# Last diagonal block product moved from stage 1 into stage 2, with the last block's row sums, scaling and halves moved behind the first two stage 2 roundings

A Trainium2 kernel in raw Bass, reviewed for correctness before it was run.

## The reference

~~~python
import numpy as np
import jax
import jax.numpy as jnp
def _softmax(x, axis=-1):
    return jax.nn.softmax(x, axis=axis)
def _gelu(x):
    return jax.nn.gelu(x, approximate=True)
def _silu(x):
    return jax.nn.silu(x)
def _sigmoid(x):
    return jax.nn.sigmoid(x)
def _layernorm(x, axis=-1, eps=1e-5):
    m = jnp.mean(x, axis=axis, keepdims=True)
    v = jnp.var(x, axis=axis, keepdims=True)
    return (x - m) / jnp.sqrt(v + eps)
def _scatter_add(tgt, idx, src, axis=0):
    return tgt.at[idx].add(src)
def _segment_sum(src, seg, n):
    return jax.ops.segment_sum(src, seg, n)
kernel_name = 'mk_adj_resnorm_d1_adj_128_269211'
def setup_inputs(seed: int = 0):
    np.random.seed(seed)
    _w = jnp.asarray
    def _rec_inputs():
        import jax
        import jax.numpy as jnp
        _gk = jax.random.key(seed)
        x = -9.806e-05 + 1 * jax.random.normal(jax.random.fold_in(_gk, 1), (8192, 128), jnp.float32)
        _a = jax.random.bernoulli(jax.random.fold_in(_gk, 2), 0.00390625, (8192, 8192))
        _a = jnp.logical_or(_a, jnp.eye(8192, dtype=bool))
        _af = _a.astype(jnp.float32)
        _af = _af * jax.random.uniform(jax.random.fold_in(_gk, 3), (8192, 8192), jnp.float32, 0.05, 1)
        adj = _af
        return x, adj
    x, adj = _rec_inputs()
    def _L0_gnn_setup():
        import jax, jax.numpy as jnp
        import numpy as np
        def _lap_mul(A, x):
            d = 1.0 / jnp.sqrt(jnp.sum(A, axis=-1))
            return d[:, None] * (A @ (d[:, None] * x))
        key = jax.random.key(seed)
        k1, k2, k3, k4, k5, k6 = jax.random.split(key, 6)
        N, D_IN, D_OUT = (4096, 128, 128)
        x = jax.random.normal(k1, (N, D_IN), dtype=jnp.float32)
        A = jax.random.uniform(k2, (N, N), dtype=jnp.float32)
        s1 = 1.0 / np.sqrt(D_IN)
        W1 = jax.random.uniform(k3, (D_IN, D_OUT), minval=-s1, maxval=s1, dtype=jnp.float32)
        b1 = jax.random.uniform(k4, (D_OUT,), minval=-s1, maxval=s1, dtype=jnp.float32)
        W2 = jax.random.uniform(k5, (D_IN, D_OUT), minval=-s1, maxval=s1, dtype=jnp.float32)
        b2 = jax.random.uniform(k6, (D_OUT,), minval=-s1, maxval=s1, dtype=jnp.float32)
        return {'x': x, 'A': A, 'W1': W1, 'b1': b1, 'W2': W2, 'b2': b2, 'sigma': 1, 'k': 4}
    _L0_gnn_all = _L0_gnn_setup()
    _L0_gnn_in = {k: v for k, v in _L0_gnn_all.items() if k in ('W1', 'b1', 'W2', 'b2', )}
    del _L0_gnn_all
    return {
        "x": x,
        "adj": adj,
        "L0_gnn_W1": _L0_gnn_in["W1"],
        "L0_gnn_b1": _L0_gnn_in["b1"],
        "L0_gnn_W2": _L0_gnn_in["W2"],
        "L0_gnn_b2": _L0_gnn_in["b2"],
    }
def reference(x, adj, L0_gnn_W1, L0_gnn_b1, L0_gnn_W2, L0_gnn_b2):
    import jax
    import jax.numpy as jnp
    def _L0_gnn_ref(x, A, W1, b1, W2, b2, sigma, k):
        import jax, jax.numpy as jnp
        import numpy as np
        def _lap_mul(A, x):
            d = 1.0 / jnp.sqrt(jnp.sum(A, axis=-1))
            return d[:, None] * (A @ (d[:, None] * x))
        z = _lap_mul(A, x) @ W1 + b1
        z = jax.nn.leaky_relu(z, negative_slope=0.1)
        sq = jnp.sum(z * z, axis=-1)
        d2 = sq[:, None] + sq[None, :] - 2.0 * (z @ z.T)
        d2 = jnp.maximum(d2, 0.0)
        S = jnp.sqrt(d2 + 1e-10)
        S = jnp.exp(-S / (2.0 * sigma))
        order = jnp.argsort(-S, axis=-1)
        ranks = jnp.argsort(order, axis=-1)
        S = jnp.where(ranks < k, S, 0.0)
        A2 = S + A
        out = _lap_mul(A2, x) @ W2 + b2
        return out
    x = _layernorm(x + _L0_gnn_ref(x, adj, L0_gnn_W1, L0_gnn_b1, L0_gnn_W2, L0_gnn_b2, 1, 4), axis=-1)
    return x
_drawn_inputs = setup_inputs
def setup_inputs(seed=0):
    import zlib
    import numpy as np
    out = dict(_drawn_inputs(seed))
    spreads = {}
    factors = {}
    for name, (base, spread) in spreads.items():
        noise = np.random.default_rng([zlib.crc32(name.encode()), seed]).standard_normal(out[name].shape)
        drawn = base * np.exp(spread * noise) if base else spread * noise
        out[name] = jnp.asarray(drawn.astype(out[name].dtype))
    for name, factor in factors.items():
        out[name] = (out[name] * factor).astype(out[name].dtype)
    return out
~~~

## The kernel before

This version passed the check below.

Parts that the change does not touch are left out, as marked.

~~~python
import itertools
import numpy as np
import concourse.bass as bass
from concourse import mybir
from contextlib import ExitStack
F32 = mybir.dt.float32
F32R = mybir.dt.float32r
U32 = mybir.dt.uint32
ALU = mybir.AluOpType
ACT = mybir.ActivationFunctionType
AX = mybir.AxisListType.X
N, D, P = 8192, 128, 128
T = N // P
BC = 512
B = N // BC
TB = BC // P
KNN, TOP = 4, 8
GT = 8
G = T // GT
HB = 9
EC = 2 * BC
NE = N // EC
SQH = B // 2
SLOTS_A, SLOTS_B = 14, 4
SLOTS_2, SLOTS_X = 6, 2
SLOTS_Y = {16: 2 * B // 4, 17: 3 * B // 4}
STREAM_END = 12
ORDER_2 = (B - 1, B - 2, 0) + tuple(range(1, B - 2))
PUT_OFF = (B - 2, B - 1)
YB = 7
DEFER = (0, 1, 2, 3, 4, 4, 3, 2, 2, 1, 0, 0, 0, 0, 0, 0)
AHEAD = 3
RAW_T = 6
BY_POOL = 2
LIGHTS, HEAVIES = range(HB), range(HB, B)
LAST = (G - 1) * GT // TB
FIN = (0, 1, 2, 9, 3, 10, 4, 11, 5, 12, 6, 7, 13, 8, 14, 15)
FIN_AT = (27, 33, 39, 46, 52, 58, 65, 71, 77, 84, 90, 96, 103, 109, 116, 129)
SLOT = TB * BC
PT = 2
PIECE = PT * BC
PIECES = GT // PT
RAW, SPLIT = 3, 2
LN_EPS, D2_EPS, SLOPE = 1e-5, 1e-10, 0.1
C_ID, C_WIN = 0, P
WIN = P + 2 * (SQH - 1)
C_E = C_WIN + WIN
C_MASK = C_E + SQH * P
C_ALL = C_MASK + 2
def constants():
    c = np.zeros((P, C_ALL), np.float32)
    c[:, C_ID:C_ID + P] = np.eye(P)
    c[:, C_WIN + 2 * (SQH - 1):C_WIN + 2 * SQH] = -0.5
    for k in range(SQH):
        c[2 * k:2 * k + 2, C_E + k * P:C_E + (k + 1) * P] = 1.0
    c[0::2, C_MASK] = 1.0
    c[1::2, C_MASK + 1] = 1.0
    return c
def held(b):
    return range(b - DEFER[b], b)
def plan_ab():
    loads, products, closed = [], [], {}
    for b in range(B):
        keep = [q for q in range(b + 1, B) if b in held(q)]
        low = list(range(b))
        high = [q for q in range(b + 1, B) if q not in keep]
        order = []
        while low or high:
            more_high = len(high) * (len(order) + 1) > 0 and len(high) >= len(low)
            order.append((high if more_high else low).pop(0))
        order += keep[::-1] + [b]
        loads.append(order)
    for b in range(B):
        on_arrival = [q for q in loads[b] if q < b and not (b in PUT_OFF and q)]
        ahead = sum(q < b - 1 and q in on_arrival for q in loads[b][:AHEAD + 1])
        late = [] if b == 0 else [(b - 1, b - 1)] + [(r, b - 1) for r in reversed(held(b - 1))]
        products.append([(b, q) for q in on_arrival[:ahead]] + late + [(b, q) for q in on_arrival[ahead:]])
    products.append([(B - 1, B - 1)] + [(r, B - 1) for r in held(B - 1)])
    two = [(b, q) for b in ORDER_2 for q in range(1, b) if b in PUT_OFF]
    two += [(b, q) for b in ORDER_2 for q in range(b + 1, B) if b not in held(q)]
    two.sort(key=lambda bq: ORDER_2.index(bq[0]))
    return loads, products, two
def plan_tail():
    quads = [(HB, h) for h in range(LAST)]
    quads += [(b, h) for b in LIGHTS for h in range(LAST, B)]
    quads += [(HB, h) for h in range(LAST, B)]
    quads += [(b, h) for b in HEAVIES[1:] for h in range(B)]
    return quads
def build(nc, x, at, W1, b1, W2, b2, consts, out, xs_dram, xh_dram, xl_dram, acc_dram):
    loads, products, two = plan_ab()
    one = [(b, q) for b in range(B) for q in loads[b]]
    n_one = len(one)
    tail = plan_tail()
    load_at = {bq: n for n, bq in enumerate(one)}
    flat = [bq for part_ in products for bq in part_]
    prod_at = {bq: n + 1 for n, bq in enumerate(flat)}
    closed = {b: max(prod_at[bq] for bq in flat if bq[0] == b) for b in range(B)}
    def left(n):
        b, q = one[n]
        if (b, q) not in prod_at:
            return n + 2
        return n + 3 if q < b else B * (q + 1) + AHEAD + 4
    n_slots = SLOTS_A + SLOTS_X + len(SLOTS_Y)
    slot_of, turn_of, before_of, now = [], [], [], [None] * n_slots
    uses = [0] * n_slots
    def next_slot(n, may):
        def free_at(k):
            if now[k] is None:
                return n_one + SLOTS_B + 1 if SLOTS_A <= k < SLOTS_A + SLOTS_X else -1
            return left(now[k]) if now[k] < n_one else now[k] + 3
        return min((free_at(k), k) for k in may)[1]
    for n in range(n_one + len(two)):
        if n < n_one - STREAM_END:
            k = next_slot(n, [*range(SLOTS_A), *(k for k, b in SLOTS_Y.items() if left(n) <= B * (b + 1))])
        elif n < n_one:
            k = next_slot(n, range(SLOTS_2))
        else:
            k = next_slot(n, [*range(SLOTS_B), *range(SLOTS_A, SLOTS_A + SLOTS_X)])
        slot_of.append(k)
        before_of.append(now[k])
        uses[k] += 1
        turn_of.append(16 * uses[k])
        now[k] = n
    last_in = {}
# ... lines 125 to 127 left out
    with ctx:
# ... lines 129 to 135 left out
        def sem(name):
            return ctx.enter_context(nc.semaphore(name))
# ... lines 138 to 151 left out
        ones = sb("ones", [P, 1])
        rowsum = sb("rowsum", [P, T])
        dsc = sb("dsc", [P, T])
        sq = sb("sq", [P, T])
        d2s = sb("d2s", [P, T])
        sval_t = sb("sval_t", [P, T * KNN])
        tiny = sb("tiny", [P, 5, GT])
        xs = R1[:, 0:N].rearrange("p (t d) -> p t d", d=D)
        cache = sb("cache", [P, SLOTS_A - SLOTS_2, TB, BC], at=top_of["zh"])
# ... lines 161 to 210 left out
        for name, where in (("raw_sq", top_of["sqn"]), ("raw_z", top_of["zl"] + 3 * SLOT * 4),
                            ("raw_ring", top_of["ring"] + 3 * SLOT * 4)):
            raw_t.append(sb(name, [P, TB, BC], at=where)[:, :, :])
        def low_tile(t):
            return xsl[:, t] if t < (G - 2) * GT else xsh[:, t + GT]
        ah_t = [sb(f"ah_t{k}", [P, TB, BC], F32R, at=top_of["ring"] + k * SLOT * 4) for k in range(2)]
        al_t = [sb("al_t0", [P, TB, BC], F32R, at=top_of["ring"] + 2 * SLOT * 4),
# ... lines 218 to 235 left out
        PS = ctx.enter_context(nc.psum_tensor("PS", [P, 8, BC], F32))
# ... lines 237 to 244 left out
        prod1 = sem("prod1")
        sums_read = sem("sums_read")
        root_ok = sem("root_ok")
        xs_ok = sem("xs_ok")
        y_saved = sem("y_saved")
# ... lines 250 to 326 left out
        def newton(link, r, root, y0, a, y1):
# ... lines 328 to 331 left out
            link(nc.vector.tensor_tensor(y1, y0, a, ALU.mult))
        blocks2 = list(ORDER_2)
        ends = list(itertools.accumulate(sum(r == b for r, q in two) for b in blocks2))
        halves = range(1, B)
        last_quad = {}
        def free_of_stage_1(eng, k):
            m = last_in[k]
            eng.wait_ge(rows_added, (B - 1) * (m // B) + max(m % B, 1))
            if one[m] in prod_at:
                eng.wait_ge(prod1, prod_at[one[m]])
        for n, (b, q) in enumerate(two):
            last_quad[b] = n + 1
        CHA, CHN, CHB = 2, 2, 8
# ... lines 345 to 353 left out
        def wait_rest(eng, u):
            if place_of[u] < BY_POOL:
                eng.wait_ge(al_pool, place_of[u] + 1)
            else:
                eng.wait_ge(al_dve, place_of[u] - BY_POOL + 1)
        def wait_halves_free(eng, u):
            if place_of[u] >= 2:
                eng.wait_ge(prod_t, halved[place_of[u] - 2] + 1)
        def wait_yf(eng, f):
            if FIN[f] in LIGHTS:
                eng.wait_ge(yf_light, n_light[f])
            else:
                eng.wait_ge(yf_heavy, n_heavy[f])
        LATE, GAP, NP = 2, 4, HB * PIECES
        early, late = (HB - LATE) * PIECES, LATE * PIECES
        turn = [[[] for _ in range(NE)] for _ in range(GT)]
        for k in range(late):
            at_k = (2 * k + 1) * NE // late
            turn[at_k // NE][at_k % NE].append((2, early + k))
        for k in range(early):
            at_k = 2 * NE + GAP + ((k + 1) * ((GT - 2) * NE - GAP) - 1) // early
            turn[at_k // NE][at_k % NE].append((1, k))
        turn_last = [[[bk for bk in cell if bk[0] == 2] for cell in row] for row in turn]
        for k in range(NP):
            at_k = 2 * NE + GAP + ((k + 1) * ((GT - 2) * NE - GAP) - 1) // NP
            turn_last[at_k // NE][at_k % NE].append((1, k))
        def is_last(g):
            return isinstance(g, int) and g == G - 1
        def pieces_at(g, j, c):
            table = turn_last if isinstance(g, int) and g == G - 1 else turn
            return [(back, k) for back, k in table[j][c] if not isinstance(g, int) or g >= back]
        def has_next(g, back, k):
            return not (isinstance(g, int) and g == G - 1 and back == 1 and k == NP - 1)
        @block.sync
        def _(sp):
# ... lines 389 to 395 left out
            sp.dma_start(b2r[:, :], b2.partition_broadcast(P)).then_inc(s_const, 16)
            for n, (b, q) in enumerate(one + two):
                m = before_of[n]
                if m is not None and m >= n_one:
# ... lines 400 to 408 left out
                if n < n_one and n % B == B // 2:
                    tiles = slice(n // B * TB, (n // B + 1) * TB)
                    sp.dma_start(xs[:, tiles], x[:, tiles]).then_inc(s_x[n // B], 16)
            sp.wait_ge(prod2, len(two))
            sp.wait_ge(y_ok, B)
            sp.dma_start(xg, x[:, 0:GT]).then_inc(s_xn, 16)
# ... lines 415 to 442 left out
            def load_xs(g):
                low = g if g < G - 2 else G - 1
                sp.dma_start(xsh[:, g * GT:(g + 1) * GT].bitcast(F32), xh_dram[g]).then_inc(s_xs[g >= 2], 16)
                dst = (xsl if g < G - 2 else xsh)[:, low * GT:(low + 1) * GT].bitcast(F32)
                sp.dma_start(dst, xl_dram[g]).then_inc(s_xs[g >= 2], 16)
            sp.wait_ge(s_split, 32 * (G - 1))
            sp.wait_ge(placed, T - 1)
            for g in range(3):
                load_t(g)
                sp.wait_ge(gram, NE * (T - 1) + g + 1)
                load_xs(g)
            sp.wait_ge(gram, NE * T)
            load_t(3)
            load_t(4)
            for g in range(3, G - 1):
                load_xs(g)
            sp.wait_ge(prodb, NP * (G - 1))
            load_t(5)
            for u in range(RAW_T, len(tail)):
                load_t(u)
                if u == LAST - 2:
                    sp.wait_ge(s_acc, 16 * HB * (G - 1))
                    sp.dma_start(acc.rearrange("p (b c) -> p b c", c=BC), acc_dram.rearrange("b p c -> p b c"))\
                      .then_inc(s_acc_in, 16)
        @block.tensor
        def _(pe):
            pe.wait_ge(const_ok, 1)
            started = [0] * B
            def product(b, q):
                n = load_at[b, q]
                first = started[b] == 0
                started[b] += 1
                pe.wait_ge(ld_a[slot_of[n]], turn_of[n])
                pe.wait_ge(xs_ok, q + 1)
                if first and b >= YB:
                    pe.wait_ge(y_saved, b - YB + 1)
                for k in range(TB):
                    i = pe.matmul(PS[:, b % YB], xs[:, q * TB + k], slots_a[slot_of[n]][:, k],
                                  start=first and k == 0, stop=prod_at[b, q] == closed[b] and k == TB - 1)
                i.then_inc(prod1, 1)
            for b in range(B):
                for r, q in products[b]:
                    product(r, q)
                pe.wait_ge(part_ok, b + 1)
                if b >= 1:
                    pe.wait_ge(sums_read, b)
                for j in range(TB):
                    i = pe.matmul(PS[:, YB, j:j + 1], part[:, j * P:(j + 1) * P], ones[:, :], start=True, stop=True)
                i.then_inc(summed, 1)
            for r, q in products[B]:
                product(r, q)
            def z_raw(pi):
                b = blocks2[pi]
                pe.wait_ge(y_ok, pi + 1)
                if pi >= 1:
                    pe.wait_ge(zn_ok, pi)
                for j in range(TB):
                    i = pe.matmul(PS[:, 4, j * P:(j + 1) * P], y[:, j * P:(j + 1) * P], w1[:, :],
                                  start=True, stop=True)
                i.then_inc(zraw, 1)
            def z_transposed(pi):
                pe.wait_ge(zn_ok, pi + 1)
                if pi >= 1:
                    pe.wait_ge(zl_ok, pi)
                    pe.wait_ge(z2_ok, pi)
                for j in range(TB):
                    i = pe.transpose(PS[:, 5, j * P:(j + 1) * P], zn[:, j], ident[:, :])
                i.then_inc(zt, 1)
            def squares(pi):
                b = blocks2[pi]
                k = b % SQH
                pe.wait_ge(z2_ok, pi + 1)
                pe.matmul(PS[:, 6 + b // SQH], window[:, 2 * (SQH - 1 - k):2 * (SQH - 1 - k) + P], z2,
                          start=b in (0, B - 1), stop=b in (SQH - 1, B - 3)).then_inc(sqs, 1)
            pe.wait_ge(y_saved, B - 2)
            pe.wait_ge(sums_read, B)
            n = 0
            for pi, b in enumerate(blocks2):
                if pi >= 2:
                    pe.wait_ge(y_ok, pi - 1)
                qs = [q for r, q in two if r == b]
                for q in qs:
                    pe.wait_ge(xl_ok, q)
                    pe.wait_ge(rnd_2, n + 1)
                    for k in range(TB):
                        pe.matmul(PS[:, 2 + pi % 2], half_of_xs(0, q)[:, k], ah_2[n % 2][:, k],
                                  start=q == qs[0] and k == 0, stop=False)
                        pe.matmul(PS[:, 2 + pi % 2], half_of_xs(1, q)[:, k], ah_2[n % 2][:, k],
                                  start=False, stop=False)
                    pe.wait_ge(al_ok, n + 1)
                    for k in range(TB):
                        i = pe.matmul(PS[:, 2 + pi % 2], half_of_xs(0, q)[:, k], al_2[n % 2][:, k],
                                      start=False, stop=q == qs[-1] and k == TB - 1)
# ... lines 536 to 568 left out
            def squares_row(i):
                if i < 2:
                    pe.wait_ge(copied, NE - 1 + i)
                else:
                    pe.wait_ge(sq_row_ok, i - 1)
                for h in range(2):
# ... lines 575 to 627 left out
            def quad(u):
                b, h = tail[u]
                light = b in LIGHTS
                bank = PS[:, 2 + b % 2] if light else PS[:, (b - HB) % 2]
                first, last = h == (LAST if light else 0), h == B - 1
                if first and light and b >= 2:
                    pe.wait_ge(light_ok, b - 1)
                if first and not light and b >= HB + 2:
                    pe.wait_ge(yf_heavy, b - HB - 1)
                if plain[u]:
# ... lines 638 to 643 left out
                    return
                pe.wait_ge(*((s_xs[0], 64) if h < 4 else (s_xs[1], 32 * (G - 3))))
                n = place_of[u]
                pe.wait_ge(rnd_t, n + 1)
                for k in range(TB):
                    t = h * TB + k
                    pe.matmul(bank, xsh[:, t], ah_t[n % 2][:, k], start=first and k == 0, stop=False)
                    pe.matmul(bank, low_tile(t), ah_t[n % 2][:, k], start=False, stop=False)
                wait_rest(pe, u)
                for k in range(TB):
                    i = pe.matmul(bank, xsh[:, h * TB + k], al_t[n % 2][:, k], start=False, stop=False)
                i.then_inc(prod_t, 1)
            def gathered(f):
                light = FIN[f] in LIGHTS
                bank = PS[:, 4 + f % 2] if light else PS[:, (FIN[f] - HB) % 2]
                if f >= 2:
                    wait_yf(pe, f - 2)
                pe.wait_ge(gs_ok, f + 1)
                for j in range(TB):
                    i = pe.matmul(bank[:, j * P:(j + 1) * P], gs[f % 2][:, j], ident[:, :],
                                  start=light, stop=True, skip_group_check=True)
                i.then_inc(u_ok, 1)
            def times_w2(f):
                wait_yf(pe, f)
                if f >= 2:
                    pe.wait_ge(var_ok, f - 1)
                for j in range(TB):
                    i = pe.matmul(PS[:, 6 + f % 2, j * P:(j + 1) * P], yf[f % 2][:, j * P:(j + 1) * P], w2[:, :],
                                  start=True, stop=True)
                i.then_inc(v_ok, 1)
            for u in range(len(tail)):
                quad(u)
                for f in range(B):
                    if u == FIN_AT[f]:
                        gathered(f)
                    if u == FIN_AT[f] + 2:
                        times_w2(f)
            times_w2(B - 1)
        @block.scalar
        def _(act):
            saved = 0
            def high_half(q):
                act.wait_ge(xs_ok, q + 1)
                if q < B - 2:
                    free_of_stage_1(act, SLOTS_2 + q // TB)
                else:
                    act.wait_ge(part_ok, B)
                act.activation(half_of_xs(0, q), xs[:, q * TB:(q + 1) * TB], ACT.Copy).then_inc(xh_ok, 1)
            for b in range(B):
                if b == B - 1:
                    for q in halves[:-1]:
                        high_half(q)
                act.wait_ge(sums_read, b + 1)
                act.activation(tiny[:, 0, 0:TB], rowsum[:, b * TB:(b + 1) * TB], ACT.Sqrt).then_inc(root_ok, 1)
                if b == B - 1:
                    high_half(B - 1)
                while saved < B and all(q <= b for r, q in flat if r == saved):
                    act.wait_ge(prod1, closed[saved])
                    for k, first in SLOTS_Y.items():
                        if first == saved:
                            free_of_stage_1(act, k)
                    act.activation(R2[:, saved * BC:(saved + 1) * BC], PS[:, saved % YB], ACT.Copy)\
                       .then_inc(y_saved, 1)
                    saved += 1
                if b < B - 1:
                    act.wait_ge(xs_ok, b + 1)
            def z_squares(pi):
                b = blocks2[pi]
                act.wait_ge(zn_ok, pi + 1)
                for j in range(TB):
                    if pi + j:
                        act.wait_ge(sq_ok, TB * pi + j)
                    act.activation(junk, zn[:, j], ACT.Square,
                                   accum_out=sq[:, b * TB + j:b * TB + j + 1]).then_inc(sq_ok, 1)
            def z_split(pi):
                b = blocks2[pi]
                act.wait_ge(zt, pi + 1)
                act.activation(zh[:, b * BC:(b + 1) * BC], PS[:, 5], ACT.Copy)
                if pi >= 1:
                    act.wait_ge(sqs, pi)
                act.activation(z2, PS[:, 5], ACT.Square).then_inc(z2_ok, 1)
            def round_2(n):
                act.wait_ge(ld_a[slot_of[n_one + n]], turn_of[n_one + n])
                if n < 2:
                    free_of_stage_1(act, SLOTS_B + n)
                else:
                    act.wait_ge(prod2, n - 1)
                act.activation(ah_2[n % 2][:, :, :], slots_a[slot_of[n_one + n]], ACT.Copy).then_inc(rnd_2, 1)
            for n in range(len(two)):
                round_2(n)
                for pi in range(B):
                    if pi >= 2 and n == min(ends[pi] + 1, len(two) - 1):
                        z_split(pi - 2)
                    if pi >= 1 and n == min(ends[pi] + 2, len(two) - 1):
                        z_squares(pi - 1)
            def s_of_distances(g):
                act.wait_ge(dist_ok, g + 1)
                act.activation(dist, dist, ACT.Sqrt).then_inc(act3, 1)
                act.wait_ge(act3, g + 1)
                act.activation(near, dist, ACT.Exp, scale=-0.5).then_inc(near_ok, 1)
            def root_of_sums(g):
                act.wait_ge(r2_ok, g + 1)
                act.activation(tiny[:, 1], tiny[:, 0], ACT.Sqrt).then_inc(root2_ok, 1)
            def round_piece(g, k):
                turns = (NP // RAW) * g + k // RAW + 1
                n, k = NP * g + k, k % NP
                act.wait_ge(ld_b[k % RAW], 16 * turns)
                if not (isinstance(g, int) and n < SPLIT):
                    act.wait_ge(prodb, n - SPLIT + 1)
                act.activation(ah[:, k % SPLIT], raw[k % RAW], ACT.Copy).then_inc(rounded, 1)
            def flush_unit(g, ib):
                act.wait_ge(prodb, PIECES * (HB * g + ib + 1))
                if not (isinstance(g, int) and g == 0 and ib == 0):
                    act.wait_ge(s_acc, 16 * (HB * g + ib))
                act.activation(flush, PS[:, 4 + ib % 3], ACT.Copy).then_inc(flushed, 1)
            def copy_squares(i):
                act.wait_ge(y_ok, B)
                act.wait_ge(sq_rows, i + 1)
                act.activation(sq_row[:, i * EC:(i + 1) * EC],
                               PS[:, 2 * (i % 2):2 * (i % 2) + 2].rearrange("p b c -> p (b c)"),
                               ACT.Copy).then_inc(sq_row_ok, 1)
            def seed(i):
                act.activation(PS[:, 0:2].rearrange("p b c -> p (b c)"), sq_row[:, i * EC:(i + 1) * EC],
                               ACT.Copy).then_inc(seeded, 1)
            def group_act(g):
                first = isinstance(g, int) and g == 0
                for j in range(GT):
                    for c in range(NE):
                        if c == 0 and not (first and j < 2):
                            act.wait_ge(placed, GT * g + j - 1)
                        if c == 0 and first and j == 0:
                            act.wait_ge(prod2, len(two))
                            act.wait_ge(xl_ok, len(halves))
                        if c == 0 and first and j == 1:
# ... lines 778 to 799 left out
                        for back, k in pieces_at(g, j, c):
                            if has_next(g, back, k):
                                round_piece(g - back, k + 1)
                            if k % PIECES == 0 and not (isinstance(g, int) and g == back and k == 0):
                                flush_unit(*((g - back, k // PIECES - 1) if k else (g - back - 1, HB - 1)))
            group_act(0)
            round_piece(0, 0)
# ... lines 807 to 832 left out
            def root_var(f):
                act.wait_ge(var_ok, f + 1)
                act.activation(rstd[f % 2], mv[f % 2][:, :, 1], ACT.Sqrt).then_inc(std_ok, 1)
            def store(f):
                act.wait_ge(out_ok, f + 1)
# ... lines 838 to 863 left out
        def _(pool):
# ... lines 865 to 871 left out
            def add_unit(g, ib):
                pool.wait_ge(flushed, HB * g + ib + 1)
                hold(pool)
                if is_first(g):
                    pool.dma_start(acc_dram[ib], flush).then_inc(s_acc, 16)
                else:
                    pool.dma_start(acc_dram[ib], flush, accum_op=ALU.add).then_inc(s_acc, 16)
            def rest_of_piece(g, k):
# ... lines 880 to 883 left out
            def scale_xg(g):
# ... lines 885 to 887 left out
                hold(pool)
                pool.tensor_tensor(xg, xg, bcast(tiny[:, 4], D), ALU.mult).then_inc(xg_scaled, 1)
            def high_of_xg(g):
                if not is_first(g):
# ... lines 892 to 901 left out
            def group_pool(g):
                first = isinstance(g, int) and g == 0
                for j in range(GT):
# ... lines 905 to 908 left out
                    for c in range(NE):
# ... lines 910 to 915 left out
                        for back, k in pieces_at(g, j, c):
                            if has_next(g, back, k):
                                rest_of_piece(g - back, k + 1)
                            if k % PIECES == 0 and not (isinstance(g, int) and g == back and k == 0):
                                add_unit(*((g - back, k // PIECES - 1) if k else (g - back - 1, HB - 1)))
            pool.wait_ge(z2_ok, 2 + GT // TB)
            pool.wait_ge(zl_ok, 2 + GT // TB)
# ... lines 923 to 951 left out
        def _(v):
# ... lines 953 to 956 left out
            link(v.tensor_copy(sel[:, :, :].rearrange("p k m -> p (k m)"), e_raw))
            v.sem_inc(const_ok, 1)
            def add_quad(b, i):
                n = B * b + i
                if i == 1:
                    v.wait_ge(ld_a[slot_of[n - 1]], turn_of[n - 1])
                else:
                    v.wait_ge(rows_added, (B - 1) * b + i - 1)
                v.wait_ge(ld_a[slot_of[n]], turn_of[n])
                other = slots_a[slot_of[n - 1]] if i == 1 else total.rearrange("p (k c) -> p k c", c=BC)
                v.tensor_tensor(total.rearrange("p (k c) -> p k c", c=BC), other, slots_a[slot_of[n]], ALU.add)\
                 .then_inc(rows_added, 1)
            def add_tiles(b):
                v.wait_ge(rows_added, (B - 1) * (b + 1))
                link(v.tensor_tensor(half, total[:, 0:2 * BC], total[:, 2 * BC:4 * BC], ALU.add))
                v.tensor_tensor(part, half[:, 0:BC], half[:, BC:2 * BC], ALU.add).then_inc(part_ok, 1)
            def read_sums(b):
                v.wait_ge(summed, b + 1)
                v.tensor_copy(rowsum[:, b * TB:(b + 1) * TB], PS[:, YB, 0:TB]).then_inc(sums_read, 1)
            def scale_xs(b):
                cols = slice(b * TB, (b + 1) * TB)
                v.wait_ge(sums_read, b + 1)
                v.wait_ge(root_ok, b + 1)
                newton(link, rowsum[:, cols], tiny[:, 0, 0:TB], tiny[:, 1, 0:TB], tiny[:, 2, 0:TB], dsc[:, cols])
                v.wait_ge(s_x[b], 16)
                v.tensor_tensor(xs[:, cols], xs[:, cols], bcast(dsc[:, cols], D), ALU.mult).then_inc(xs_ok, 1)
            for b in range(B):
                for i in range(1, B):
                    add_quad(b, i)
                    if b >= 1 and i == 1:
                        read_sums(b - 1)
                    if b >= 1 and i == 2:
                        scale_xs(b - 1)
                add_tiles(b)
            def low_half(q):
                v.wait_ge(xh_ok, q)
                if q < B - 2:
                    free_of_stage_1(v, SLOTS_2 + B // TB + q // TB)
                v.tensor_tensor(half_of_xs(1, q), xs[:, q * TB:(q + 1) * TB], half_of_xs(0, q).bitcast(F32),
                                ALU.subtract).then_inc(xl_ok, 1)
            for q in halves[:-1]:
                low_half(q)
            read_sums(B - 1)
            scale_xs(B - 1)
            low_half(B - 1)
            def make_y(pi):
                b = blocks2[pi]
                v.wait_ge(y_saved, b + 1)
                if pi >= 1:
                    v.wait_ge(zraw, pi)
                cols = R2[:, b * BC:(b + 1) * BC]
                v.wait_ge(prod2, last_quad[b])
                v.tensor_tensor(y, cols, PS[:, 2 + pi % 2], ALU.add).then_inc(y_ok, 1)
            def make_z(pi):
                b = blocks2[pi]
                v.wait_ge(zraw, pi + 1)
                if pi >= 1:
                    v.wait_ge(zt, pi)
                    v.wait_ge(sq_ok, TB * pi)
                for j in range(TB):
                    t = b * TB + j
                    i = v.scalar_tensor_tensor(zn[:, j], PS[:, 4, j * P:(j + 1) * P], dsc[:, t:t + 1], b1r[:, :],
                                               ALU.mult, ALU.add)
                link(i)
                v.scalar_tensor_tensor(zn, zn, SLOPE, zn, ALU.mult, ALU.max).then_inc(zn_ok, 1)
            def make_zl(pi):
                b = blocks2[pi]
                cols = slice(b * BC, (b + 1) * BC)
                v.wait_ge(z2_ok, pi + 1)
                v.tensor_tensor(zl[:, cols], PS[:, 5], zh[:, cols].bitcast(F32), ALU.subtract).then_inc(zl_ok, 1)
            def rest_2(n):
                v.wait_ge(rnd_2, n + 1)
                if n < 2:
                    v.wait_ge(prod1, len(flat))
                else:
                    v.wait_ge(prod2, n - 1)
                v.tensor_tensor(al_2[n % 2][:, :, :], slots_a[slot_of[n_one + n]], ah_2[n % 2][:, :, :].bitcast(F32),
                                ALU.subtract).then_inc(al_ok, 1)
            def squares_split(h):
                v.wait_ge(sqs, SQH + 2 if h == 0 else B)
                link(v.tensor_copy(sqn[:, h], PS[:, 6 + h]))
                link(v.tensor_tensor(spare, PS[:, 6 + h], sqn[:, h].bitcast(F32), ALU.subtract))
                link(v.tensor_scalar(spare, spare, masks[:, 1:2], None, ALU.mult))
                link(v.scalar_tensor_tensor(sqn[:, h], sqn[:, h].bitcast(F32), masks[:, 0:1], spare, ALU.mult, ALU.add))
                v.sem_inc(sqn_ok, 1)
            for n in range(len(two)):
                rest_2(n)
                for pi in range(B):
                    if n == min(ends[pi] + 1, len(two) - 1):
                        make_y(pi)
                        if pi >= 1:
                            make_z(pi - 1)
                        if pi >= 2:
                            make_zl(pi - 2)
                        if blocks2[pi] == B - 5:
                            squares_split(0)
            make_z(B - 1)
            make_zl(B - 2)
            make_zl(B - 1)
            squares_split(1)
            K3 = GT + CHA + CHB
            def base3(g):
                return K3 * g - (0 if is_first(g) else CHA + CHB)
            def find(g, j):
                before = 0 if is_first(g) else CHA if j == 0 else CHA + CHB
                between = 0 if is_first(g) or j else CHN
                v.wait_ge(copied, NE * (GT * g + j + 1))
                hold(v)
                v.max(top[:, j], score[j % 2]).then_inc(dve3, 1)
                v.wait_ge(dve3, base3(g) + before + j + 1)
                hold(v)
                if between:
                    near_sums(g - 1, Link(v, dve3, base3(g) + CHA + 1))
                    hold(v)
                v.max_index(place[:, j], top[:, j], score[j % 2]).then_inc(placed, 1)
            def chain_a(g):
                lk = Link(v, dve3, base3(g + 1))
                v.wait_ge(placed, GT * (g + 1))
                lk(v.tensor_scalar(dist, top[:, :, 0:KNN], -2.0, None, ALU.mult))
                lk(v.tensor_tensor(dist, dist, bcast(sq[:, bass.ds(g * GT, GT)], KNN), ALU.add))
                assert lk.n == CHA
                v.tensor_scalar(dist, dist, 0.0, D2_EPS, ALU.max, ALU.add).then_inc(dist_ok, 1)
                hold(v)
                v.tensor_copy(sidx[:, bass.ds(g * GT, GT)], place[:, :, 0:KNN]).then_inc(idx_ok, 1)
                v.wait_ge(idx_ok, g + 1)
                hold(v)
            def chain_b(g, behind):
                lk = Link(v, dve3, base3(g + 1) + CHA + behind + CHN)
                scale_of_rows(g, lk)
                v.sem_inc(d2_ok, 1)
                assert lk.n == CHB - CHN
            def near_sums(g, lk):
                tiles = bass.ds(g * GT, GT)
                v.wait_ge(near_ok, g + 1)
                lk(v.tensor_reduce(tiny[:, 2], near, AX, ALU.add))
                v.tensor_tensor(tiny[:, 0], tiny[:, 2], rowsum[:, tiles], ALU.add).then_inc(r2_ok, 1)
                v.wait_ge(r2_ok, g + 1)
                hold(v)
                lk(v.tensor_copy(sval[:, tiles], near))
            def scale_of_rows(g, lk):
                tiles, d2g = bass.ds(g * GT, GT), tiny[:, 4]
                v.wait_ge(root2_ok, g + 1)
                if not is_first(g):
                    hold(v)
                    v.wait_ge(xg_ok, g)
                newton(lk, tiny[:, 0], tiny[:, 1], tiny[:, 3], tiny[:, 2], d2g)
                hold(v)
                lk(v.tensor_copy(d2s[:, tiles], d2g))
            def scale_last_xg(g):
                v.wait_ge(s_xn, 16 * (g + 1))
                v.tensor_tensor(xg, xg, bcast(tiny[:, 4], D), ALU.mult).then_inc(xg_ok, 1)
            def group_dve(g):
                if not is_first(g):
# ... lines 1110 to 1202 left out
def kernel(x, adj, L0_gnn_W1, L0_gnn_b1, L0_gnn_W2, L0_gnn_b2):
# ... lines 1204 to 1214 left out
    ins = {k: nc.dram_tensor(k, a.shape, F32, kind="ExternalInput").ap() for k, a in arrays.items()}
    out = nc.dram_tensor("out", (P, T, D), F32, kind="ExternalOutput").ap()
    xs_dram = nc.dram_tensor("xs_dram", (N, D), F32, kind="Internal").ap()
    xh_dram, xl_dram = (nc.dram_tensor(n, (G, P, GT, D), F32, kind="Internal").ap() for n in ("xh_dram", "xl_dram"))
    acc_dram = nc.dram_tensor("acc_dram", (HB, P, BC), F32, kind="Internal").ap()
# ... lines 1220 to 1223 left out
~~~

## The change

The product of block (15, 15) was the only stage 1 work that had to wait for the last block's row sums, root and scaling. The change drops it from `products` and adds it to `two`, where it runs as a split product like the others. ACT and DVE then prepare the first two stage 2 tiles before they finish the last block's root, scaled `xs` and its high and low halves. The chain from sum to scaled block is thus hidden behind work that does not depend on it.

~~~diff
--- before.py
+++ after.py
@@ -74,10 +74,9 @@
         on_arrival = [q for q in loads[b] if q < b and not (b in PUT_OFF and q)]
         ahead = sum(q < b - 1 and q in on_arrival for q in loads[b][:AHEAD + 1])
         late = [] if b == 0 else [(b - 1, b - 1)] + [(r, b - 1) for r in reversed(held(b - 1))]
         products.append([(b, q) for q in on_arrival[:ahead]] + late + [(b, q) for q in on_arrival[ahead:]])
-    products.append([(B - 1, B - 1)] + [(r, B - 1) for r in held(B - 1)])
-    two = [(b, q) for b in ORDER_2 for q in range(1, b) if b in PUT_OFF]
+    two = [(b, q) for b in ORDER_2 for q in range(1, b + (b == B - 1)) if b in PUT_OFF]
     two += [(b, q) for b in ORDER_2 for q in range(b + 1, B) if b not in held(q)]
     two.sort(key=lambda bq: ORDER_2.index(bq[0]))
     return loads, products, two
 def plan_tail():
@@ -488,10 +487,8 @@
                     pe.wait_ge(sums_read, b)
                 for j in range(TB):
                     i = pe.matmul(PS[:, YB, j:j + 1], part[:, j * P:(j + 1) * P], ones[:, :], start=True, stop=True)
                 i.then_inc(summed, 1)
-            for r, q in products[B]:
-                product(r, q)
             def z_raw(pi):
                 b = blocks2[pi]
                 pe.wait_ge(y_ok, pi + 1)
                 if pi >= 1:
@@ -688,16 +685,17 @@
                     free_of_stage_1(act, SLOTS_2 + q // TB)
                 else:
                     act.wait_ge(part_ok, B)
                 act.activation(half_of_xs(0, q), xs[:, q * TB:(q + 1) * TB], ACT.Copy).then_inc(xh_ok, 1)
+            def root_of_block(b):
+                act.wait_ge(sums_read, b + 1)
+                act.activation(tiny[:, 0, 0:TB], rowsum[:, b * TB:(b + 1) * TB], ACT.Sqrt).then_inc(root_ok, 1)
             for b in range(B):
                 if b == B - 1:
                     for q in halves[:-1]:
                         high_half(q)
-                act.wait_ge(sums_read, b + 1)
-                act.activation(tiny[:, 0, 0:TB], rowsum[:, b * TB:(b + 1) * TB], ACT.Sqrt).then_inc(root_ok, 1)
-                if b == B - 1:
-                    high_half(B - 1)
+                else:
+                    root_of_block(b)
                 while saved < B and all(q <= b for r, q in flat if r == saved):
                     act.wait_ge(prod1, closed[saved])
                     for k, first in SLOTS_Y.items():
                         if first == saved:
@@ -730,8 +728,11 @@
                     act.wait_ge(prod2, n - 1)
                 act.activation(ah_2[n % 2][:, :, :], slots_a[slot_of[n_one + n]], ACT.Copy).then_inc(rnd_2, 1)
             for n in range(len(two)):
                 round_2(n)
+                if n == 1:
+                    root_of_block(B - 1)
+                    high_half(B - 1)
                 for pi in range(B):
                     if pi >= 2 and n == min(ends[pi] + 1, len(two) - 1):
                         z_split(pi - 2)
                     if pi >= 1 and n == min(ends[pi] + 2, len(two) - 1):
@@ -995,11 +996,8 @@
                 v.tensor_tensor(half_of_xs(1, q), xs[:, q * TB:(q + 1) * TB], half_of_xs(0, q).bitcast(F32),
                                 ALU.subtract).then_inc(xl_ok, 1)
             for q in halves[:-1]:
                 low_half(q)
-            read_sums(B - 1)
-            scale_xs(B - 1)
-            low_half(B - 1)
             def make_y(pi):
                 b = blocks2[pi]
                 v.wait_ge(y_saved, b + 1)
                 if pi >= 1:
@@ -1040,8 +1038,12 @@
                 link(v.scalar_tensor_tensor(sqn[:, h], sqn[:, h].bitcast(F32), masks[:, 0:1], spare, ALU.mult, ALU.add))
                 v.sem_inc(sqn_ok, 1)
             for n in range(len(two)):
                 rest_2(n)
+                if n == 1:
+                    read_sums(B - 1)
+                    scale_xs(B - 1)
+                    low_half(B - 1)
                 for pi in range(B):
                     if n == min(ends[pi] + 1, len(two) - 1):
                         make_y(pi)
                         if pi >= 1:
~~~

## The check

The check is the build for the chip, then a run in the instruction-level simulator with its race detector on. The run must end, and the outputs must be finite and agree with the reference within bounds. The ways it can end:

A. it passes
B. a data race: two accesses to the same memory (SBUF, PSUM or DRAM) that nothing orders, a PSUM bank conflict among them
C. a semaphore race: a wait that different increments can meet, or an increment or clear that is not ordered with a wait and can change what the wait sees
D. deadlock or hang: instructions wait on each other for ever, whether the build finds the cycle, the simulator stops, or the run times out
E. NaN or inf turns up in an output or on the way
F. wrong values: finite, but they differ from the reference by more than the check allows
G. a read of memory that was never written or still holds another tile's data, or an access out of bounds
H. the build refuses the kernel: no space, an operand or instruction that the hardware rules do not allow, or a check of the builder such as low-precision accumulation
I. the chip stops the program with an error

## The review, before the run

**Coverage.** `DEFER[15]` is 0, so `held(15)` is empty and the removed list held only (15, 15). Row 15 now has q = 0 in `flat` and q = 1..15 in `two`. Row 14 keeps 0 and 14 in `flat`, and 1..13 and 15 in `two`. Nothing is lost or doubled. `len(two)`, `ends`, `last_quad` and `closed` are all derived from the lists.

**PSUM of row 15.** `closed[15]` is now `prod_at[15, 0]`. That product is both first and closing, so start falls at k = 0 and stop at k = 3, in bank 1. `products[15]` is (15, 0), (14, 14), so row 15 closes before row 14.

ACT therefore saves row 15 at b = 14, right after row 14, under `act.wait_ge(prod1, closed[saved])`. Slot 17 shares that part of R2 and was released when row 12 was saved. Stage 2 accumulates in banks 2 and 3 after `pe.wait_ge(y_saved, B - 2)`, so banks 0 and 1 are not disturbed. Bank 7 is guarded by `pe.wait_ge(sums_read, B)`.

**Deadlock.**
- DVE reaches `read_sums(15)` only after `rest_2(0)` and `rest_2(1)`. These need `rnd_2` at 2 and `prod1` at `len(flat)`.
- `prod1` gets there in `products[15]`, which needs `xs_ok` at 15, not 16.
- ACT's first two rounds need `rows_added` for slots 4 and 5, and two loads. The last twelve stage 1 loads rotate over slots 0..5, and none of them now has a product.
- Tiles 256..259 fit slots 0..3. The extra slots are estimated free only at 261, so a wait on them cannot block the first two loads.
- Then `summed` 16 gives `sums_read` 16, `root_ok` 16, `xs_ok` 16, `xh_ok` 15 and `xl_ok` 15. No link points back.
- PE needs `xl_ok` at 15 only at n = 14. `rest_2(2)` needs `prod2` at 1, which PE reaches once `sums_read` is 16.

**Counts.** `root_ok`, `sums_read`, `xs_ok`, `xh_ok`, `xl_ok` and `y_saved` each keep one producing engine and their old totals (16, 16, 16, 15, 15, 16). `link` counts in emission order, so the moved `newton` stays consistent.

**Small buffers.** `tiny[:, 0]` is rewritten by the last root after `sums_read` 16, which follows the linked `newton` of block 14. Outside `scale_xs` itself, `dsc` of block 15 is first used in `make_z(0)`, well after n = 1. The halves of blocks 14 and 15 still wait for `part_ok` at B.

**Least trusted place: `al_2`.** Its definition is not shown. `rest_2` guards its first two writes with `prod1` at `len(flat)` rather than with a slot release. That points to the R1 storage under `xs`, which is four slots wide and probably shared with the two extra slots.

Previously every block of `xs` was dead at that point. Now block 15 is still live when `rest_2(0)` and `rest_2(1)` write. If `al_2` covers blocks 0..7, this is safe. PE is done by `prod1`, ACT's high halves are done by the `xh_ok` waits, and DVE's own low halves come earlier in its queue. If `al_2` covered blocks 12..15, it would overwrite x of block 15, and `scale_xs(15)` would race with PE reading `al_2[1]`. The lower half is the natural layout, with the extra slots placed after it.

A weaker doubt is that `low_half` reads `xs` and `rest_2` then writes over it on the same engine with no semaphore between. The Trainium skill's Vector engine page warns about same-engine read-after-write. This is write-after-read in one FIFO.

**Extra slots.** By the slot plan they are first filled around n = 263. The tile before that reuses the slot of tile 258, which `rest_2(2)` reads, and `rest_2(2)` follows `low_half(15)`. The load is late enough, provided the unshown SP wait covers that read.

**Numerics.** (15, 15) now uses the same three-term split as the other stage 2 blocks, so the error stays at their level.

Chances: A 72, B 14, C 2, D 4, E 1, F 4, G 1, H 1, I 1.

Forecast: A

## The result

The version failed with a data race.

~~~text
RaceCondition: Single-core race (core 0)
WRITE(al_20_79) without proper synchronization with prior op READ(R1_49) which is DVE instruction #380, but this WRITE is only synchronized with DVE instructions through #379.
Prior Instruction I-16714 : DVE TensorTensor wait:S[rows_added]>=217 out=[dt.float32r@xsl_76_set+512:[[8192, 128], [1, 512]]] in=[dt.float32@R1_49_set+512:[[16384, 128], [1, 512]], dt.float32@xsh_75_set+512:[[8192, 128], [1, 512]]] op=AluOpType.subtract  update:S[xl_ok]++1
Current Instruction I-16755 : DVE TensorTensor wait:S[prod1]>=130 out=[dt.float32r@al_20_79_set:[[2048, 128], [1, 2048]]] in=[dt.float32@ring_51_set+4096:[[8192, 128], [1, 2048]], dt.float32@ah_20_77_set:[[2048, 128], [1, 2048]]] op=AluOpType.subtract  update:S[al_ok]++1
~~~

## The repair

A later version passed the same check. Against the failing version:

~~~diff
--- before.py
+++ after.py
@@ -503,22 +503,22 @@
                     pe.wait_ge(zl_ok, pi)
                     pe.wait_ge(z2_ok, pi)
                 for j in range(TB):
                     i = pe.transpose(PS[:, 5, j * P:(j + 1) * P], zn[:, j], ident[:, :])
                 i.then_inc(zt, 1)
             def squares(pi):
                 b = blocks2[pi]
                 k = b % SQH
                 pe.wait_ge(z2_ok, pi + 1)
+                pe.wait_ge(sums_read, B)
                 pe.matmul(PS[:, 6 + b // SQH], window[:, 2 * (SQH - 1 - k):2 * (SQH - 1 - k) + P], z2,
                           start=b in (0, B - 1), stop=b in (SQH - 1, B - 3)).then_inc(sqs, 1)
             pe.wait_ge(y_saved, B - 2)
-            pe.wait_ge(sums_read, B)
             n = 0
             for pi, b in enumerate(blocks2):
                 if pi >= 2:
                     pe.wait_ge(y_ok, pi - 1)
                 qs = [q for r, q in two if r == b]
                 for q in qs:
                     pe.wait_ge(xl_ok, q)
                     pe.wait_ge(rnd_2, n + 1)
                     for k in range(TB):
@@ -1019,18 +1019,19 @@
                 v.scalar_tensor_tensor(zn, zn, SLOPE, zn, ALU.mult, ALU.max).then_inc(zn_ok, 1)
             def make_zl(pi):
                 b = blocks2[pi]
                 cols = slice(b * BC, (b + 1) * BC)
                 v.wait_ge(z2_ok, pi + 1)
                 v.tensor_tensor(zl[:, cols], PS[:, 5], zh[:, cols].bitcast(F32), ALU.subtract).then_inc(zl_ok, 1)
             def rest_2(n):
                 v.wait_ge(rnd_2, n + 1)
                 if n < 2:
+                    v.wait_ge(xl_ok, len(halves) - 1)
                     v.wait_ge(prod1, len(flat))
                 else:
                     v.wait_ge(prod2, n - 1)
                 v.tensor_tensor(al_2[n % 2][:, :, :], slots_a[slot_of[n_one + n]], ah_2[n % 2][:, :, :].bitcast(F32),
                                 ALU.subtract).then_inc(al_ok, 1)
             def squares_split(h):
                 v.wait_ge(sqs, SQH + 2 if h == 0 else B)
                 link(v.tensor_copy(sqn[:, h], PS[:, 6 + h]))
                 link(v.tensor_tensor(spare, PS[:, 6 + h], sqn[:, h].bitcast(F32), ALU.subtract))
~~~

## Which parts matter

Each of these was run through the same check:

- only the part of the repair at lines 512 to 512 (from `pe.matmul(PS[:, 6 + b // SQH], window[:, 2 * (SQH - 1 - k):2 * (SQH - `) of the failing version: failed with a data race, as before
- only the part of the repair at lines 515 to 515 (from `pe.wait_ge(sums_read, B)`) of the failing version: failed with a data race, as before
- only the part of the repair at lines 1028 to 1028 (from `v.wait_ge(prod1, len(flat))`) of the failing version: passed the check

## Why

**The two instructions.** The prior operation increments `xl_ok` and writes `xsl`, so it is a `low_half`. It reads R1 at offset 512. Since `xs = R1[:, 0:N]` and a block has `TB * D` = 512 elements, it is block 1, the first q in `halves`.

The current operation increments `al_ok`, waits for `prod1` and uses the buffers numbered 0. It is therefore `rest_2(0)` writing `al_2[0]`. The tile `al_20` is 2048 elements wide, or four blocks of `xs`, and the tool finds that it overlaps the part of R1 that `low_half(1)` reads. The conflict is a write after a read, with both operations on DVE.

**What orders them after the change.** `rest_2(0)` has two waits, and neither reaches a low half.
- `prod1` at 130 is `len(flat)`. The products now wait at most for `xs_ok` at 15, which is `scale_xs(14)`. DVE issues that inside the adds of block 15, before any low half.
- `rnd_2` at 1 comes from ACT. Before it, `high_half(14)` ran `act.wait_ge(part_ok, B)`. That proves DVE finished `part` in `add_tiles(15)`.

In DVE order `part` is the compute instruction directly before `low_half(1)`. This fits "#380" and "through #379" exactly if waits are not numbered. ACT and PE do not wait for `xl_ok` before these points.

**What ordered them before.** There were at least three chains, and the change cut them all.
- `prod1` at `len(flat)` included (15, 15). That product waits for `xs_ok` at 16, which is `scale_xs(15)`, placed after the first fourteen low halves.
- DVE itself ran `read_sums(15)` and then `v.wait_ge(sums_read, b + 1)` in `scale_xs(15)`, both after those low halves and before `rest_2(0)`.
- `rnd_2` at 1 came after `high_half(15)` in ACT's order, and that waits for `xs_ok` at 16.

Moving the product to stage 2 removed the first chain. Moving `read_sums(B - 1)` and `scale_xs(B - 1)` behind `rest_2(1)` removed the second. Moving `high_half(B - 1)` behind `round_2(1)` removed the third. The kept line `v.wait_ge(prod1, len(flat))` looks the same but now proves less. Which of these chains the checker relied on is not shown.

**The repair.** The line that matters is `v.wait_ge(xl_ok, len(halves) - 1)` in `rest_2` for n < 2. The run with only this part passed. In the code shown, `xl_ok` is incremented only by `low_half`. The value is 14, which is exactly the number of low halves issued before `rest_2(0)`. Waiting for 15 would wait on `low_half(15)`, which the same engine issues only after `rest_2(1)`, so it would hang (not run). The added wait states the needed order directly, so it is a cure and not only a silenced check.

The move of `pe.wait_ge(sums_read, B)` from before the stage 2 loop into `squares` has nothing to do with the fault. Each half of that move, run alone, failed with a data race as before. By the code it lets PE begin stage 2 products before the last sums are read, and keeps the wait in front of the use of banks 6 and 7.

**Not settled.** The address of `al_2` is left out. The message shows only that `al_20` touches block 1. Whether `al_2[1]` would have been reported next is not shown, but the same wait precedes its write.

## On a chip

Probably only the checker objects: both operations are on DVE, which the Trainium skill's TensorE page calls strict FIFO, and a four-block tile touching block 1 reaches no further than block 5, so at least nine low halves stand between its last reader and the write. The Vector engine page measures stale same-engine read-after-write without a semaphore, gone with one intervening operation. Nothing shown measures a write after a read, and nothing was run on a chip.

## The review in hindsight

The review named the right buffer, `al_2`, and the right neighbour, the storage under `xs`, but cleared the case that failed.

The step that went wrong is: "If `al_2` covers blocks 0..7, this is safe. PE is done by `prod1`, ACT's high halves are done by the `xh_ok` waits, and DVE's own low halves come earlier in its queue." For two engines it asked which wait proves completion. For DVE it accepted queue order. It returned to the point and dismissed it again: "This is write-after-read in one FIFO."

The visible code argued against that. ACT waits for its own previous square, `act.wait_ge(sq_ok, TB * pi + j)`, before it rewrites `junk`, although the new square needs no data from that one. DVE waits for its own `rows_added` between adds and threads `link` through its chains. So this kernel does not count program order as synchronisation.

The review also saw that (15, 15) had left `flat`, and used `xs_ok` at 15 instead of 16 only to rule out a deadlock. Asking what else the old 16 had proved leads to `scale_xs(15)`, then to the low halves before it, and then to `rest_2` with no substitute.

The address of `al_2` is left out, so its overlap could only be guessed; the guess of the lower blocks agrees with the message.

## What to carry to other kernels

When a product or step is moved out of a counted list, look at every wait on that list's length: the line stays the same while the set of finished work that it proves shrinks. Follow the removed item's own waits back to find the orderings it carried by chance, and give each one that is still needed a direct wait. Here the race detector did not accept queue order on DVE, not even for a write after a read. Where an engine waits on its own increments, check that the count includes none that it issues after the wait.
